# A change to a kernel

A Trainium2 kernel in Tile. Each change is traced through the code before it is run; then its result is given, and at the end why.

## The inputs

The reference program's inputs, by name, type and shape:

~~~text
L0_attn_x: float32 [1, 2048, 512]
L0_attn_w_qkv: float32 [512, 1536]
L0_attn_w_out: float32 [512, 512]
L0_attn_q_gain: float32 [16]
L0_ffn_gate_w: float32 [512, 8]
L0_ffn_w_gate: float32 [8, 512, 352]
L0_ffn_w_up: float32 [8, 512, 352]
L0_ffn_w_down: float32 [8, 352, 512]
L0_ffn_sw_gate: float32 [512, 704]
L0_ffn_sw_up: float32 [512, 704]
L0_ffn_sw_down: float32 [704, 512]
~~~

## The kernel

This version passes the check below. Parts that the changes do not touch are left out, as marked.

~~~python
from contextlib import ExitStack
import numpy as np
import concourse.bass as bass
import concourse.tile as tile
from concourse import mybir
from concourse.masks import make_causal_mask, make_identity
from concourse._compat import with_exitstack
F32 = mybir.dt.float32
AF = mybir.ActivationFunctionType
ALU = mybir.AluOpType
AX = mybir.AxisListType
PSUM = bass.MemoryType.PSUM
P = 128
S = 2048
DM = 512
NH = 16
HD = 32
NC = DM // P
QB = 512
NB = S // QB
NT = S // P
TPB = QB // P
NE = 8
HE = 352
EPS_QK = 1e-6
EPS_LN = 1e-5
MASKED = -1e30
GAIN_MAX = 40.0
def rope_table():
    half = HD // 2
    inv_freq = np.float32(10000.0) ** (-np.arange(half, dtype=np.float32) / np.float32(half))
    theta = np.arange(S, dtype=np.float32)[:, None] * inv_freq[None, :]
    return np.concatenate([np.cos(theta), np.sin(theta)], axis=1).astype(np.float32)
# ... lines 34 to 36 left out
):
    nc = tc.nc
    with (
        tc.tile_pool(name="fconst", bufs=1) as fc,
        tc.tile_pool(name="f1", bufs=1) as f1,
        tc.tile_pool(name="f2", bufs=2) as f2,
        tc.tile_pool(name="f3", bufs=3) as f3,
        tc.tile_pool(name="fps_s", bufs=2, space=PSUM) as ps_s,
        tc.tile_pool(name="fps_av", bufs=1, space=PSUM) as ps_av,
        tc.tile_pool(name="fps_m", bufs=3, space=PSUM) as ps_m,
    ):
        ones = fc.tile([P, 32], F32, name="ones")
        nc.gpsimd.memset(ones, 1.0)
        KV, Q, PR = 7, 4, 3
        taken = [0]
        def carve(n, c):
            taken[0] += n
            return mem[:, taken[0] - n : taken[0]].rearrange("p (c m) -> p c m", c=c)
# ... lines 55 to 63 left out
        def psum(name):
            if scores_idle[0]:
                lone[0] += 1
                if lone[0] % 7 in (3, 5):
                    lone[1] = ps_s.tile([P, 2, QB], F32, tag="s", name=name)
                    return lone[1][:, 0, :]
                if lone[0] % 7 in (4, 6):
                    return lone[1][:, 1, :]
            return ps_m.tile([P, QB], F32, tag="m", name=name)
        due = {}
        now = [0]
        def later(k, what):
            due.setdefault(now[0] + k, []).append(what)
        def x_transposed(t):
            def step():
                pst = psum(f"fps_xT{t}")
                for c in range(NC):
                    nc.tensor.transpose(pst[:, c * P : (c + 1) * P], xs[t][:, c * P : (c + 1) * P], ident)
                nc.scalar.copy(xT[:, t, :], pst)
            return [step]
# ... lines 84 to 87 left out
            def part(cs):
                if not ps:
                    ps.append(psum(f"fps_qkv{u}_{tl}")[:, 0 : 3 * P].rearrange("p (s m) -> p s m", s=3))
                for c in cs:
                    nc.tensor.matmul(
                        ps[0],
                        xT[:, t, c * P : (c + 1) * P],
                        wq_sb[c].rearrange("p (s m) -> p s m", s=3)[:, :, g * P : (g + 1) * P],
                        start=(c == 0),
                        stop=(c == NC - 1),
                    )
            def first():
                part((0, 1))
            def second():
                part((2, 3))
                nc.scalar.copy(qk_at[u % 2][:, tl, :].rearrange("p (s m) -> p s m", s=2), ps[0][:, 0:2, :])
                nc.scalar.copy(v_at[u % KV][:, tl, :], ps[0][:, 2, :])
                if tl == TPB - 1:
                    norm_rope(u)
            return [first, second]
        def norm_rope(u):
# ... lines 109 to 112 left out
            rn = small.tile([P, 2 * NH], F32, tag="rn", name=f"frn{u}")
# ... lines 114 to 122 left out
            def squares():
                nc.scalar.activation(sq, flat, AF.Square)
            def lengths():
                nc.vector.tensor_reduce(rn, sq.rearrange("p (h d) -> p h d", d=HD), AX.X, ALU.add)
            seed = []
            def roots():
                seed.append(inv_sqrt_seed(nc, small, rn, EPS_QK, f"frn{u}"))
            def scale():
                inv_sqrt_step(nc, small, rn, rn, EPS_QK, seed[0], f"frn{u}")
                gains4 = gain[:, 4 * g : 4 * g + 4].unsqueeze(1).to_broadcast([P, TPB, 4])
                nc.vector.tensor_tensor(rn4[:, :, 0, :], rn4[:, :, 0, :], gains4, ALU.mult)
                nc.vector.tensor_tensor(heads, heads, rn.unsqueeze(2).to_broadcast([P, 2 * NH, HD]), ALU.mult)
# ... lines 135 to 158 left out
        EARLY = 2
        def qk_transposed(u, s):
            def step():
                psr = psum(f"fps_qkT{u}_{s}")
                for tl in range(TPB):
                    nc.tensor.transpose(
                        psr[:, tl * P : (tl + 1) * P], qk_at[u % 2][:, tl, s * P : (s + 1) * P], ident
                    )
                dst = q_at[u % Q] if s == 0 else k_at[u % KV].rearrange("p t m -> p (t m)")
                if s == 0:
                    nc.vector.tensor_copy(dst, psr)
                else:
                    nc.scalar.copy(dst, psr)
                ready.add((u, s))
            return step
        res = {}
        def fetch(t):
            res[t] = f3.tile([P, DM], F32, tag="res", name=f"fres{t}")
            nc.sync.dma_start(res[t], x[0, t * P : (t + 1) * P, :])
        def project(t):
            ps = []
            def part(gs):
                if not ps:
                    ps.append(psum(f"fps_o{t}"))
                for g in gs:
                    nc.tensor.matmul(
                        ps[0], xs[t][:, g * P : (g + 1) * P], wo_sb[:, g, :], start=(g == 0), stop=(g == NC - 1)
                    )
            def first():
                part((0, 1))
            def second():
# ... lines 190 to 192 left out
                stats = small.tile([P, 6], F32, tag="ln_stats", name=f"fstats{t}")
                nc.vector.bn_stats(stats, r)
                mv = small.tile([P, 2], F32, tag="ln_mv", name=f"fmv{t}")
                nc.vector.bn_aggr(mv, stats)
                seed = []
                def normed():
                    rstd = small.tile([P, 1], F32, tag="ln_rstd", name=f"frstd{t}")
                    inv_sqrt_step(nc, small, rstd, mv[:, 1:2], EPS_LN, seed[0], f"fln{t}")
                    nc.vector.tensor_scalar(xs[t], r, mv[:, 0:1], rstd, ALU.subtract, ALU.mult)
                    nc.sync.dma_start(x1d[t * P : (t + 1) * P, :], xs[t])
                    shorts.append((now[0] + 1, gate_transposed(t), None))
                    if t + 2 < NT:
                        fetch(t + 2)
# ... lines 206 to 208 left out
        def gate_transposed(t):
            def step():
                psx = psum(f"fps_x1T{t}")
                for c in range(NC):
                    nc.tensor.transpose(psx[:, c * P : (c + 1) * P], xs[t][:, c * P : (c + 1) * P], ident)
                x1T = x1T_at[t]
                nc.scalar.copy(x1T, psx)
                x1T_done(t, x1T)
                shorts.insert(0, (now[0] + 1, gate(t, x1T), None))
            return step
        def gate(t, x1T):
            def step():
                pg = psum(f"fps_gate{t}")
                for c in range(NC):
                    nc.tensor.matmul(
                        pg[:, 0:NE], x1T[:, c * P : (c + 1) * P], gw[:, c, :], start=(c == 0), stop=(c == NC - 1)
                    )
                nc.vector.tensor_copy(logits[:, t, :], pg[:, 0:NE])
            return step
        units = [(g, b, kt) for g in range(NC) for b in range(NB) for kt in range(TPB * (b + 1))]
        NU = len(units)
# ... lines 230 to 233 left out
        def offset(n):
            g, b, kt = units[n]
            return max(0, kt * P - b * QB)
        pss = {}
        def scores(n):
# ... lines 239 to 241 left out
            pss[n] = [ps_s.tile([P, 2, QB], F32, tag="s", name=f"fps_s{n}_{j}") for j in range(2)]
# ... lines 243 to 251 left out
        def exps(n, j):
            off = offset(n)
            nc.scalar.activation(
                pr_at[n % PR][:, 2 * j : 2 * j + 2, off:], pss[n][j][:, :, off:], AF.Exp, bias=neg_gmax
            )
            if j == 1:
                del pss[n]
        def causal(n):
            g, b, kt = units[n]
            if kt >= b * TPB:
                off = offset(n)
                d = pr_at[n % PR][:, :, off : off + P]
                nc.gpsimd.affine_select(d, d, [[0, 4], [1, P]], ALU.is_ge, 0.0, base=0, channel_multiplier=-1)
        def sums(n):
# ... lines 266 to 270 left out
            if kt == 1:
                accs[g, b] = (
                    f2.tile([P, 3, QB], F32, tag="acc3", name=f"facc3_{g}_{b}"),
                    f2.tile([P, 1, QB], F32, tag="acc1", name=f"facc1_{g}_{b}"),
# ... lines 275 to 282 left out
        def values(n):
# ... lines 284 to 286 left out
            if kt == 0:
                avs[g, b] = ps_av.tile([P, QB], F32, tag="av", name=f"fps_av{g}_{b}")
# ... lines 289 to 296 left out
            if kt == TPB * b + TPB - 1:
                y = f2.tile([P, QB], F32, tag="y", name=f"fy{g}_{b}")
                nc.scalar.copy(y, avs.pop((g, b)))
                shorts.insert(0, (now[0] + 1, normalize(g, b, y), None))
        def normalize(g, b, y):
            def step():
                pm = psum(f"fps_sum{g}_{b}")
                for i in range(4):
                    acc = accs[g, b][i // 3]
                    nc.tensor.matmul(pm[32 * i : 32 * i + 32, :], ones, acc[:, i % 3, :], start=True, stop=True)
                del accs[g, b]
                rec = f1.tile([P, QB], F32, tag="rec", name=f"frec{g}_{b}")
                nc.scalar.activation(rec, pm, AF.Ln)
                nc.scalar.activation(rec, rec, AF.Exp, scale=-1.0)
                later(1, lambda: divide(rec, pm))
            def divide(rec, pm):
                nc.vector.tensor_tensor(pm, pm, rec, ALU.mult)
                nc.vector.scalar_tensor_tensor(rec, pm, -2.0, rec, ALU.add, ALU.mult)
                by_tile = lambda a: a.rearrange("p (t m) -> p t m", t=TPB)
                nc.vector.scalar_tensor_tensor(
                    xa[:, b * TPB : (b + 1) * TPB, g * P : (g + 1) * P], by_tile(y), -1.0, by_tile(rec), ALU.mult, ALU.mult
                )
                if g == NC - 1:
                    if b == 0:
                        fetch(0)
                        fetch(1)
                    queue.extend((None, project(b * TPB + tl)) for tl in range(TPB))
# ... lines 324 to 329 left out
        def may_start(u, n):
            if u is None:
                return True
            old = u - KV
            return (u < 2 or (u - 2, 1) in ready) and (old < 0 or n - 2 > last_of[old // NB * NB + NB - 1])
        def long_step(n):
            if not running:
                if not queue or not may_start(queue[0][0], n):
                    return False
                running.extend(queue.pop(0)[1])
            running.pop(0)()
            if not running and not read and (not queue or queue[0][0] is None):
                read.append(n)
                x_is_read()
            return True
        def short_step(n):
            for i, (at, step, u) in enumerate(shorts):
                if at <= n and (u is None or u < Q or n > last_of[u - Q]):
                    del shorts[i]
                    step()
                    return True
            return False
        with tc.manual_schedule():
            tiles = [(u, tl) for u in range(NB) for tl in range(TPB)]
            def tile_step(i):
                if i + 2 < NT:
                    x_transposed(i + 2)[0]()
                for step in qkv(*tiles[i]):
                    step()
# ... lines 359 to 372 left out
            while n < NU + 2 or queue or running or shorts or due:
# ... lines 374 to 387 left out
                if n < NT - EARLY * TPB:
                    tile_step(n + EARLY * TPB)
                else:
                    long_step(n)
                if 0 <= n - 2 < NU:
# ... lines 393 to 399 left out
EW = 2 * NC * HE + 3 * DM
NTILES = (2 * S + NE * (P - 1)) // P
I32 = mybir.dt.int32
def load_expert(nc, dst, g_src, u_src, d_src):
    n = NC * HE
    full = HE // P
    nc.sync.dma_start(dst[:, 0:n].rearrange("p (c h) -> p c h", c=NC), g_src.rearrange("(c p) h -> p c h", p=P))
    nc.sync.dma_start(dst[:, n : 2 * n].rearrange("p (c h) -> p c h", c=NC), u_src.rearrange("(c p) h -> p c h", p=P))
    d = dst[:, 2 * n :].rearrange("p (c m) -> p c m", c=3)
    nc.sync.dma_start(d[:, 0:full, :], d_src[0 : full * P, :].rearrange("(c p) m -> p c m", p=P))
    nc.sync.dma_start(d[0 : HE - full * P, full, :], d_src[full * P : HE, :])
def inv_sqrt(nc, pool, dst, src, eps, name):
    n = src.shape[-1]
    y = pool.tile([P, n], F32, tag=f"is_y{n}", name=f"{name}_y")
    w = pool.tile([P, n], F32, tag=f"is_w{n}", name=f"{name}_w")
    nc.vector.tensor_scalar(src, src, eps, None, ALU.add)
    nc.vector.tensor_scalar(y.bitcast(I32), src.bitcast(I32), -0.5, float(0x5F3759DF), ALU.mult, ALU.add)
    for i in range(3):
        nc.vector.tensor_tensor(w, src, y, ALU.mult)
        nc.vector.scalar_tensor_tensor(w, w, -0.5, y, ALU.mult, ALU.mult)
        nc.vector.scalar_tensor_tensor(dst if i == 2 else y, w, 1.5, y, ALU.add, ALU.mult)
def inv_sqrt_seed(nc, pool, src, eps, name):
    n = src.shape[-1]
    y = pool.tile([P, n], F32, tag=f"is_y{n}", name=f"{name}_y")
    nc.scalar.activation(y, src, AF.Ln, bias=eps)
    nc.scalar.activation(y, y, AF.Exp, scale=-0.5)
    return y
def inv_sqrt_step(nc, pool, dst, src, eps, y, name):
    n = src.shape[-1]
    w = pool.tile([P, n], F32, tag=f"is_w{n}", name=f"{name}_w")
    nc.vector.scalar_tensor_tensor(w, src, eps, y, ALU.add, ALU.mult)
    nc.vector.scalar_tensor_tensor(w, w, -0.5, y, ALU.mult, ALU.mult)
    nc.vector.scalar_tensor_tensor(dst, w, 1.5, y, ALU.add, ALU.mult)
def shared_parts(shared):
    full = 2 * HE // P * P
    cut = lambda lo, n, c: shared[:, lo : lo + n].rearrange("p (c h) -> p c h", c=c)
    n = NC * full
    return cut(0, n, NC), cut(n, n, NC), cut(2 * n, NC * P, NC), cut(2 * n + NC * P, (full // P + 1) * DM, full // P + 1)
def load_shared_expert(nc, shared, sw_gate, sw_up, sw_down):
    wg, wu, wm, wd = shared_parts(shared)
    full = 2 * HE // P * P
    half = P // 2
    by_chunk = lambda a: a.rearrange("(c p) h -> p c h", p=P)
    nc.sync.dma_start(wg, by_chunk(sw_gate[:, 0:full]))
    nc.sync.dma_start(wu, by_chunk(sw_up[:, 0:full]))
    nc.sync.dma_start(wm[:, :, 0:half], by_chunk(sw_gate[:, full:]))
    nc.sync.dma_start(wm[:, :, half:], by_chunk(sw_up[:, full:]))
    nc.sync.dma_start(wd[:, 0 : full // P, :], by_chunk(sw_down[0:full, :]))
    nc.sync.dma_start(wd[half:, full // P, :], sw_down[full:, :])
def gate_logits(tc, xs, gw, logits, ident, x1T_place, x1T_done):
    nc = tc.nc
    with tc.tile_pool(name="ps_gl", bufs=2, space=PSUM) as ps_gl:
        for t in range(NT):
            pst = ps_gl.tile([P, DM], F32, tag="x", name=f"ps_glT{t}")
            for c in range(NC):
                nc.tensor.transpose(pst[:, c * P : (c + 1) * P], xs[t][:, c * P : (c + 1) * P], ident)
            x1T = x1T_place(t)
            nc.scalar.copy(x1T, pst)
            x1T_done(t, x1T)
            pg = ps_gl.tile([P, NE], F32, tag="g", name=f"ps_gl{t}")
# ... lines 460 to 462 left out
def sparse_moe(tc, big, shared, xs, ident, logits, w_gate, w_up, w_down, x1d, x1Td, x1T_kept, idxd, yd, accd, out):
    nc = tc.nc
    NHC = (HE + P - 1) // P
    widths = [min(P, HE - c * P) for c in range(NHC)]
    with (
        tc.tile_pool(name="mconst", bufs=1) as mc,
        tc.tile_pool(name="m1", bufs=1) as m1,
        tc.tile_pool(name="m2", bufs=2) as m2,
        tc.tile_pool(name="m4", bufs=4) as m4,
        tc.tile_pool(name="m5", bufs=5) as m5,
        tc.tile_pool(name="ps_x", bufs=1, space=PSUM) as ps_x,
        tc.tile_pool(name="ps_gu", bufs=2, space=PSUM) as ps_gu,
        tc.tile_pool(name="ps_h", bufs=1, space=PSUM) as ps_h,
        tc.tile_pool(name="ps_d", bufs=2, space=PSUM) as ps_d,
    ):
        ones = mc.tile([P, P], F32, name="mones")
        nc.gpsimd.memset(ones, 1.0)
        lent_early = big[:, 5 * EW + NT // 2 * DM : 6 * EW]
        before = lent_early[:, 0:P]
        nc.gpsimd.affine_select(before, ones, [[1, P]], ALU.is_gt, 0.0, base=0, channel_multiplier=-1)
        rank = lent_early[:, P : 2 * P].rearrange("p (t e) -> p t e", t=NT)
        for e in range(NE):
            nc.gpsimd.memset(rank[:, :, e : e + 1], float(NE - e))
        table = mc.tile([P, NTILES], I32, name="table")
        nc.gpsimd.iota(table, [[P, NTILES]], base=0, channel_multiplier=0)
        tile_starts = mc.tile([P, NTILES], F32, name="tile_starts")
        nc.vector.tensor_copy(tile_starts, table)
        number = mc.tile([P, NT], I32, name="number")
        nc.gpsimd.iota(number, [[P, NT]], base=0, channel_multiplier=1)
        rows_of = mc.tile([P, NTILES], I32, name="rows_of")
        taken = [(NE - 1) * EW]
        def lent(n):
            taken[0] += n
            return big[:, taken[0] - n : taken[0]]
        CH = 6
        BT = 2
        W = BT * P
        def hidden(a):
            return a.rearrange("p (c m) -> p c m", c=CH)
        hid_lent = [hidden(lent(CH * W)) for _ in range(2)]
        spare = m1.tile([P, CH * W], F32, name="spare")
        def layer_norm(dst, src, name):
            stats = m2.tile([P, 6], F32, tag="ln_stats", name=f"stats{name}")
            nc.vector.bn_stats(stats, src)
            mv = m2.tile([P, 2], F32, tag="ln_mv", name=f"mv{name}")
            nc.vector.bn_aggr(mv, stats)
            rstd = m2.tile([P, 1], F32, tag="ln_rstd", name=f"rstd{name}")
            inv_sqrt(nc, m2, rstd, mv[:, 1:2], EPS_LN, f"ln{name}")
            nc.vector.tensor_scalar(dst, src, mv[:, 0:1], rstd, ALU.subtract, ALU.mult)
        def by_expert(name):
            return lent(NT * NE).rearrange("p (t e) -> p t e", t=NT)
        sc = by_expert("sc")
        def wide(a):
            return a.unsqueeze(2).to_broadcast([P, NT, NE])
        def reduced(src, op, name):
            r = mc.tile([P, NT], F32, name=name)
            nc.vector.tensor_reduce(r, src, AX.X, op)
            return r
        nc.vector.tensor_tensor(sc, logits, wide(reduced(logits, ALU.max, "lmax")), ALU.subtract)
        nc.scalar.activation(sc, sc, AF.Exp)
        rsum = mc.tile([P, NT], F32, name="rsum")
        nc.vector.reciprocal(rsum, reduced(sc, ALU.add, "lsum"))
        nc.vector.tensor_tensor(sc, sc, wide(rsum), ALU.mult)
        hots, tops = [], []
# ... lines 527 to 543 left out
        pc = ps_h.tile([P, 2, NE * NT], F32, tag="h", name="ps_count")
        def count():
            nc.tensor.matmul(pc[:, 0, :], before, flat, start=True, stop=True)
            nc.tensor.matmul(pc[:, 1, :], ones, flat, start=True, stop=True)
        slot_i = mc.tile([P, 2, NT], I32, name="slot_i")
        upto_flat = lent(NE * NT)
        slot_f, of_tile_f = (lent(2 * NT).rearrange("p (k t) -> p k t", k=2) for _ in range(2))
        def place():
            tot = sc.rearrange("p t e -> p (t e)")
            nc.vector.tensor_copy(tot, pc[:, 1, :])
            upto = upto_flat.rearrange("p (e t) -> p e t", e=NE)
            nc.vector.tensor_tensor_scan(
                upto_flat, chain.rearrange("p e t -> p (e t)"), tot, 0.0, ALU.mult, ALU.add
            )
            up_i = m1.tile([P, NE], I32, name="up_i")
            nc.vector.tensor_scalar(up_i, upto[:, :, NT - 1], float(P - 1), None, ALU.add)
            pos = upto
            nc.vector.tensor_tensor(upto_flat, pc[:, 0, :], upto_flat, ALU.add)
            nc.vector.tensor_tensor(upto_flat, upto_flat, tot, ALU.subtract)
            whole_i = m1.tile([P, NE], I32, name="whole_i")
            nc.vector.tensor_scalar(whole_i, up_i, 7, 7, ALU.arith_shift_right, ALU.logical_shift_left)
            whole = m1.tile([P, NE], F32, name="whole")
            nc.vector.tensor_copy(whole, whole_i)
            ends = m1.tile([P, NE], F32, name="ends")
            nc.vector.tensor_tensor_scan(ends, ones[:, 0:NE], whole, 0.0, ALU.mult, ALU.add)
            first = m1.tile([P, NE], F32, name="first_slot")
            nc.vector.tensor_tensor(first, ends, whole, ALU.subtract)
            nc.vector.tensor_tensor(pos, pos, first.unsqueeze(2).to_broadcast([P, NE, NT]), ALU.add)
            slot = slot_f
            for k in range(2):
                mine = chain
                nc.vector.tensor_tensor(mine, pos, by_e[k], ALU.mult)
                nc.vector.tensor_reduce(slot[:, k, :], mine.rearrange("p e t -> p t e"), AX.X, ALU.add)
            nc.vector.tensor_copy(slot_i, slot)
            of_tile = m1.tile([P, 2, NT], I32, name="of_tile")
            nc.vector.tensor_scalar(of_tile, slot_i, 7, None, ALU.arith_shift_right)
            nc.vector.tensor_copy(of_tile_f, of_tile)
            nc.vector.tensor_scalar(slot, slot, float(NTILES), None, ALU.mult)
            nc.vector.scalar_tensor_tensor(slot, of_tile_f, float(1 - P * NTILES), slot, ALU.mult, ALU.add)
            at = m1.tile([P, 2, NT], I32, name="slot_at")
            nc.vector.tensor_copy(at, slot)
            past = m5.tile([P, DM], F32, tag="row", name="past")[:, 0 : NTILES * (NE - 1)]
            past = past.rearrange("p (i e) -> p i e", i=NTILES)
            nc.vector.tensor_tensor(
                past,
                ends[:, 0 : NE - 1].unsqueeze(1).to_broadcast([P, NTILES, NE - 1]),
                tile_starts.unsqueeze(2).to_broadcast([P, NTILES, NE - 1]),
                ALU.is_le,
            )
            expert = tile_starts
            nc.vector.tensor_reduce(expert, past, AX.X, ALU.add)
            nc.vector.tensor_scalar(table, expert, float(EW), None, ALU.mult)
            stores = []
            for t in range(NT):
                for k in range(2):
                    store = nc.gpsimd.indirect_dma_start(
                        idxd,
                        bass.IndirectOffsetOnAxis(ap=at[:, k, t : t + 1], axis=0),
                        number[:, t : t + 1],
                        None,
                    )
                    for other in stores:
                        tc.declare_no_dep(store.ins, other.ins, reason="no two tokens have the same slot")
                    stores.append(store)
            nc.gpsimd.dma_start(rows_of, idxd.rearrange("(p i) o -> p (i o)", i=NTILES))
        def load_routed(e):
            load_expert(nc, big[:, e * EW : (e + 1) * EW], w_gate[e], w_up[e], w_down[e])
        HALF = NT // 2
        NBL = NT // BT
        wg, wu, wm, wd = shared_parts(shared)
        hids, held = {}, {}
        def block_of_x(b):
            if b < NBL // 2:
                a = x1T_kept[:, b * BT * DM : (b + 1) * BT * DM]
            else:
                n = b - NBL // 2
                a = spare[:, 0 : BT * DM] if n == 0 else big[:, (n - 1) * BT * DM : n * BT * DM]
            return a
        def read_block(b):
            n = b - NBL // 2
            nc.sync.dma_start(block_of_x(b), x1Td[:, n * BT * DM : (n + 1) * BT * DM])
        def hid_of(b):
            if b == NBL // 2 - 1:
                return hidden(spare[:, :])
            if b < NBL // 2:
                return hid_lent[b % 2]
            return hidden(big[:, (3 * BT * DM + b % 2 * CH * W) :][:, 0 : CH * W])
        def shared_up(b, j):
            x = block_of_x(b).rearrange("p (t c m) -> p t c m", t=BT, c=NC)
            hid = hid_of(b)
            name = f"s{b}_{j}"
            def product(tag, w, lo):
                ps = ps_gu.tile([P, W], F32, tag=tag, name=f"ps_{tag}{name}")
                for c in range(NC):
                    nc.tensor.matmul(
                        ps.rearrange("p (t m) -> p t m", t=BT),
                        w[:, c, lo : lo + P],
                        x[:, :, c, :],
                        start=(c == 0),
                        stop=(c == NC - 1),
                    )
                return ps
            if j < CH - 1:
                pg = product("g", wg, j * P)
                act = m2.tile([P, HE], F32, tag="h", name=f"act{name}")[:, 0:W]
                nc.scalar.activation(act, pg, AF.Silu)
                pu = product("u", wu, j * P)
                nc.vector.tensor_tensor(hid[:, j, :], pu, act, ALU.mult)
            else:
                half = P // 2
                pm = product("u", wm, 0)
                act = m2.tile([P, HE], F32, tag="h", name=f"act{name}")[:, 0:W]
                nc.scalar.activation(act[half:, :], pm[:half, :], AF.Silu)
                nc.vector.tensor_tensor(hid[half:, j, :], pm[half:, :], act[half:, :], ALU.mult)
        def shared_down(b, done):
            hid = hid_of(b)
            for tl in range(BT):
                t = b * BT + tl
                pd = ps_d.tile([P, DM], F32, tag="d", name=f"ps_ds{t}")
                for j in range(CH):
                    lo = 0 if j < CH - 1 else P // 2
                    nc.tensor.matmul(
                        pd,
                        hid[lo:, j, tl * P : (tl + 1) * P],
                        wd[lo:, j, :],
                        start=(j == 0),
                        stop=(j == CH - 1),
                    )
                done(t, pd)
        DIRECT = 2 * BT
        def row_of(t):
            if t < DIRECT:
                held[t] = xs[t]
            else:
                held[t] = m5.tile([P, DM], F32, tag="row", name=f"x1_{t}")
                nc.sync.dma_start(held[t], x1d[t * P : (t + 1) * P, :])
        def first_done(t, pd):
            x1 = held.pop(t)
            acc = m5.tile([P, DM], F32, tag="row", name=f"acc{t}") if t < DIRECT else x1
            nc.vector.tensor_tensor(acc, pd, x1, ALU.add)
            nc.sync.dma_start(accd[t * P : (t + 1) * P, :], acc)
        class Tile:
            pass
        def fetch(i):
            if i < NTILES:
                r = m5.tile([P, DM], F32, tag="row", name=f"rows{i}")
                nc.gpsimd.indirect_dma_start(
                    r, None, x1d, bass.IndirectOffsetOnAxis(ap=rows_of[:, i : i + 1], axis=0)
                )
                fetched[i] = r
        fetched = {}
        def transposed(i):
            src = fetched.pop(i)
            pst = ps_x.tile([P, NC, P], F32, tag="x", name=f"ps_xT{i}")
            for c in range(NC):
                nc.tensor.transpose(pst[:, c, :], src[:, c * P : (c + 1) * P], ident)
            xT = m2.tile([P, NC, P], F32, tag="xT", name=f"xT{i}")
            nc.any.tensor_copy(xT, pst)
            return xT
        def hidden_transposed(i, h):
            ph = ps_h.tile([P, NHC, P], F32, tag="h", name=f"ps_hT{i}")
            for c, w in enumerate(widths):
                nc.tensor.transpose(ph[:w, c, :], h[:, c * P : c * P + w], ident)
            hT = m2.tile([P, NHC, P], F32, tag="hT", name=f"hT{i}")
            nc.any.tensor_copy(hT[:, 0 : NHC - 1, :], ph[:, 0 : NHC - 1, :])
            nc.any.tensor_copy(hT[: widths[-1], NHC - 1, :], ph[: widths[-1], NHC - 1, :])
            return hT
        def down(i, hT, at_e):
            pd = ps_d.tile([P, DM], F32, tag="d", name=f"ps_dr{i}")
            for c, w in enumerate(widths):
                nc.tensor.matmul(
                    pd,
                    hT[:w, c, :],
                    big[:w, bass.ds(at_e + (2 * NC * HE + c * DM), DM)],
                    start=(c == 0),
                    stop=(c == NHC - 1),
                )
            y = m4.tile([P, DM], F32, tag="y", name=f"y{i}")
            nc.any.tensor_copy(y, pd)
            nc.sync.dma_start(yd[i * P : (i + 1) * P, :], y)
        def with_experts(t, acc):
            for k in range(2):
                y = m4.tile([P, DM], F32, tag="y", name=f"y{k}_{t}")
                nc.gpsimd.indirect_dma_start(
                    y, None, yd, bass.IndirectOffsetOnAxis(ap=slot_i[:, k, t : t + 1], axis=0)
                )
                nc.vector.scalar_tensor_tensor(acc, y, tops[k][:, t : t + 1], acc, ALU.mult, ALU.add)
        def finish(t, acc):
            layer_norm(acc, acc, t)
            nc.sync.dma_start(out[0, t * P : (t + 1) * P, :], acc)
        def read_rows(b):
            for t in range(b * BT, (b + 1) * BT):
                row_of(t)
            for t in range(b * BT - HALF, (b + 1) * BT - HALF):
                held[t] = m5.tile([P, DM], F32, tag="row", name=f"old{t}")
                nc.sync.dma_start(held[t], accd[t * P : (t + 1) * P, :])
        def early_rows(t):
            with_experts(t, held[t])
        def old_rows(t):
            acc = held.pop(t)
            with_experts(t, acc)
            finish(t, acc)
        def second_done(t, pd):
            acc = held.pop(t)
            nc.vector.tensor_tensor(acc, pd, acc, ALU.add)
            finish(t, acc)
        with tc.manual_schedule(engines={mybir.EngineType.PE, mybir.EngineType.SP}):
            loads = {(0, 0): 0, (0, 3): 1, (1, 0): 2, (1, 3): 3, (2, 0): 4, (2, 3): 6, (3, 1): 7, (3, 5): 5}
            for b in range(NBL // 2):
                for j in range(CH):
                    shared_up(b, j)
                    if j == 0:
                        if b > 0:
# ... lines 757 to 764 left out
            for i in range(3):
                fetch(i)
            xT = transposed(0)
            shared_down(NBL // 2 - 1, first_done)
            read_block(NBL // 2)
            prev = None
            for i in range(NTILES):
                fetch(i + 3)
                at_e = nc.tensor.value_load(table[0:1, i : i + 1], min_val=0, max_val=(NE - 1) * EW)
                gu = []
                for kind, at in (("g", 0), ("u", NC * HE)):
                    ps = ps_gu.tile([P, HE], F32, tag=kind, name=f"ps_{kind}r{i}")
                    for c in range(NC):
                        nc.tensor.matmul(
                            ps,
                            xT[:, c, :],
                            big[:, bass.ds(at_e + (at + c * HE), HE)],
                            start=(c == 0),
                            stop=(c == NC - 1),
                        )
                    if kind == "g":
                        h = m2.tile([P, HE], F32, tag="h", name=f"h{i}")
                        nc.scalar.activation(h, ps, AF.Silu)
                        if prev is not None:
                            hT = hidden_transposed(prev[0], prev[1])
                        if i + 1 < NTILES:
                            next_xT = transposed(i + 1)
                    else:
                        nc.vector.tensor_tensor(h, ps, h, ALU.mult)
                if prev is not None:
                    down(prev[0], hT, prev[2])
                prev = (i, h, at_e)
                xT = next_xT
            work = {}
            for b in range(NBL // 2, NBL):
                first = b * BT
                work[b] = [lambda t=first + k: early_rows(t) for k in range(BT)]
                work[b] += [lambda t=first - HALF + k: old_rows(t) for k in range(BT)]
            for b in range(NBL // 2, NBL):
                for j in range(CH):
                    shared_up(b, j)
                    if j == 0:
                        if b == NBL // 2:
                            hT = hidden_transposed(prev[0], prev[1])
                            down(prev[0], hT, prev[2])
                        else:
                            shared_down(b - 1, second_done)
                        read_rows(b)
                        if b + 1 < NBL:
                            read_block(b + 1)
                    elif work[b]:
                        work[b].pop(0)()
            shared_down(NBL - 1, second_done)
def general_attention(tc, mem, more, x1d, xs, wq_sb, wo_sb, gain, rope_sb, ident, pow_mh, layer_norm, small):
    nc = tc.nc
    with (
        tc.tile_pool(name="aconst2", bufs=1) as ac,
        tc.tile_pool(name="pp", bufs=6) as pp,
        tc.tile_pool(name="ps_s", bufs=5, space=PSUM) as ps_s,
        tc.tile_pool(name="ps_av", bufs=1, space=PSUM) as ps_av,
        tc.tile_pool(name="ps_m", bufs=2, space=PSUM) as ps_m,
    ):
        mask = ac.tile([P, P], F32, name="mask")
# ... lines 828 to 831 left out
        ] for i in range(2))
        def turn(at, n, t, w):
            return more[:, at + t % n * w : at + (t % n + 1) * w]
        sq_at = mem[:, 2 * NB * NC * QB : 2 * NB * NC * QB + 2 * DM]
        qks, qTs = {}, {}
        def qkv(t):
            b, tl = divmod(t, TPB)
            pst = ps_m.tile([P, QB], F32, tag="m", name=f"ps_xT{t}")
            for c in range(NC):
                nc.tensor.transpose(pst[:, c * P : (c + 1) * P], xs[t][:, c * P : (c + 1) * P], ident)
            xT = turn(0, 2, t, DM).rearrange("p (c m) -> p c m", c=NC)
            nc.vector.tensor_copy(xT.rearrange("p c m -> p (c m)"), pst)
            qk = turn(2 * DM, 2, t, 2 * DM)
            for s in range(3):
                psq = ps_m.tile([P, QB], F32, tag="m", name=f"ps_qkv{t}_{s}")
                for c in range(NC):
                    nc.tensor.matmul(
                        psq,
                        xT[:, c, :],
                        wq_sb[c][:, s * DM : (s + 1) * DM],
                        start=(c == 0),
                        stop=(c == NC - 1),
                    )
                dst = qk[:, s * DM : (s + 1) * DM] if s < 2 else vn[b][:, tl, :]
                nc.scalar.copy(dst, psq)
            sq = sq_at
            nc.gpsimd.tensor_tensor(sq, qk, qk, ALU.mult)
            rn = small.tile([P, 2 * NH], F32, tag="rn", name=f"rn{t}")
            nc.vector.tensor_reduce(rn, sq.rearrange("p (h d) -> p h d", d=HD), AX.X, ALU.add)
            nc.gpsimd.tensor_scalar(rn, rn, EPS_QK, None, ALU.add)
            nc.gpsimd.tensor_tensor(rn, rn, pow_mh, ALU.pow)
            nc.gpsimd.tensor_tensor(rn[:, 0:NH], rn[:, 0:NH], gain, ALU.mult)
# ... lines 864 to 880 left out
        def qk_transposed(t):
            b, tl = divmod(t, TPB)
            qk = qks.pop(t)
            qTs[t] = turn(6 * DM, 3, t, DM).rearrange("p (c m) -> p c m", c=NC)
            for s, dst in ((0, qTs[t]), (1, kT[b][:, :, tl * P : (tl + 1) * P])):
                psr = ps_m.tile([P, NC, P], F32, tag="m", name=f"ps_qkT{t}_{s}")
                for g in range(NC):
                    at = s * DM + g * P
                    nc.tensor.transpose(psr[:, g, :], qk[:, at : at + P], ident)
                nc.vector.tensor_copy(dst, psr)
        sums, yT, avs = {}, {}, {}
        def probabilities(t, g, i):
            b, tl = divmod(t, TPB)
            r = slice(32 * i, 32 * i + 32)
            if i == 0:
                sums[t, g] = small.tile([P, 4, NB], F32, tag="sums", name=f"sums{t}_{g}")
            mx = small.tile([P, NB], F32, tag="mx", name=f"mx{t}_{g}_{i}")
            st = []
            for j in range(b + 1):
                w = QB if j < b else (tl + 1) * P
                ps = ps_s.tile([P, QB], F32, tag="s", name=f"ps_s{t}_{g}_{i}_{j}")
# ... lines 902 to 911 left out
            if b > 0:
                nm = small.tile([P, 1], F32, tag="nm", name=f"nm{t}_{g}_{i}")
# ... lines 914 to 916 left out
            for j, (ps, w) in enumerate(st):
                e = pp.tile([P, QB], F32, tag="p", name=f"p{t}_{g}_{i}_{j}")
# ... lines 919 to 923 left out
        def values(t, g, i, pr):
            b, tl = divmod(t, TPB)
            h = 4 * g + i
            if i == 0:
                avs[t, g] = ps_av.tile([P, P], F32, tag="av", name=f"ps_av{t}_{g}")
            av = avs[t, g]
            for j, (e, w) in enumerate(pr):
                pm = ps_m.tile([P, QB], F32, tag="m", name=f"ps_pT{t}_{g}_{i}_{j}")
                for at in range(0, w, P):
                    nc.tensor.transpose(pm[:, at : at + P], e[:, at : at + P], ident)
                pT = pp.tile([P, QB], F32, tag="pT", name=f"pT{t}_{g}_{i}_{j}")
# ... lines 935 to 948 left out
            rec = small.tile([P, 4], F32, tag="rec", name=f"rec{t}_{g}")
# ... lines 950 to 954 left out
            wide = small.tile([P, 4, HD], F32, tag="wide", name=f"wide{t}_{g}")
            nc.gpsimd.tensor_copy(wide, rec.unsqueeze(2).to_broadcast([P, 4, HD]))
            pm = ps_m.tile([P, QB], F32, tag="m", name=f"ps_rec{t}_{g}")
            nc.tensor.transpose(pm[:, 0:P], wide.rearrange("p h d -> p (h d)"), ident)
            recT = small.tile([P, P], F32, tag="recT", name=f"recT{t}_{g}")
            nc.any.tensor_copy(recT, pm[:, 0:P])
            nc.vector.tensor_tensor(yT[t][:, g, :], avs.pop((t, g)), recT, ALU.mult)
        def project(t):
            y = yT.pop(t)
            po = ps_m.tile([P, QB], F32, tag="m", name=f"ps_o{t}")
            for c in range(NC):
                nc.tensor.matmul(po, y[:, c, :], wo_sb[:, c, :], start=(c == 0), stop=(c == NC - 1))
            nc.vector.tensor_tensor(xs[t], po, xs[t], ALU.add)
            layer_norm(xs[t], xs[t])
            nc.sync.dma_start(x1d[t * P : (t + 1) * P, :], xs[t])
# ... lines 970 to 973 left out
        last = None
# ... lines 975 to 1006 left out
):
    nc = tc.nc
    const = ctx.enter_context(tc.tile_pool(name="const", bufs=1))
    small = ctx.enter_context(tc.tile_pool(name="small", bufs=4))
    nc.scalar.preload_act_table_set("natural_log_exp_and_others")
    ident = const.tile([P, P], F32, name="ident")
    make_identity(nc, ident)
    pow_mh = const.tile([P, 32], F32, name="pow_mh")
    nc.gpsimd.memset(pow_mh, -0.5)
    big = const.tile([P, NE * EW], F32, name="big")
    shared = const.tile([P, 2 * EW], F32, name="shared")
    gw = const.tile([P, NC, NE], F32, name="gw")
    logits = const.tile([P, NT, NE], F32, name="logits")
    taken = [NE * EW]
    def carve(n):
        taken[0] -= n
        return big[:, taken[0] : taken[0] + n]
    xa = carve(NT * DM).rearrange("p (t m) -> p t m", t=NT)
    xs = [xa[:, t, :] for t in range(NT)]
    dram = ctx.enter_context(tc.tile_pool(name="dram", bufs=1, space=bass.MemoryType.DRAM))
    x1d = dram.tile([S, DM], F32, name="x1d")
    x1Td = dram.tile([P, NT // 2 * DM], F32, name="x1Td")
    idxd = dram.tile([NTILES * P, 1], I32, name="idxd")
    yd = dram.tile([NTILES * P, DM], F32, name="yd")
    accd = dram.tile([S // 2, DM], F32, name="accd")
    x1T_kept = big[:, 5 * EW : 5 * EW + NT // 2 * DM]
    def x1T_done(t, a):
        n = t - NT // 2
        if n >= 0:
            nc.sync.dma_start(x1Td[:, n * DM : (n + 1) * DM], a)
    def layer_norm(dst, src):
        stats = small.tile([P, 6], F32, tag="ln_stats", name="ln_stats")
        nc.vector.bn_stats(stats, src)
        mv = small.tile([P, 2], F32, tag="ln_mv", name="ln_mv")
        nc.vector.bn_aggr(mv, stats)
        rstd = small.tile([P, 1], F32, tag="ln_rstd", name="ln_rstd")
        nc.gpsimd.tensor_scalar(rstd, mv[:, 1:2], EPS_LN, None, ALU.add)
        nc.gpsimd.tensor_tensor(rstd, rstd, pow_mh[:, 0:1], ALU.pow)
        nc.vector.tensor_scalar(dst, src, mv[:, 0:1], rstd, ALU.subtract, ALU.mult)
    def load_shared():
        load_shared_expert(nc, shared, sw_gate, sw_up, sw_down)
    with tc.tile_pool(name="aconst", bufs=1) as ac, tc.tile_pool(name="asmall", bufs=3) as asmall:
        gain = ac.tile([P, NH], F32, name="gain")
        nc.sync.dma_start(gain, q_gain.partition_broadcast(P))
        wq_sb = [carve(3 * DM) for _ in range(NC)]
        def load_x(b):
            for t in range(b * TPB, (b + 1) * TPB):
                nc.sync.dma_start(xs[t], x[0, t * P : (t + 1) * P, :])
        def load_w(g):
            cols = slice(g * P, (g + 1) * P)
            for c in range(NC):
                nc.sync.dma_start(
                    wq_sb[c].rearrange("p (s m) -> p s m", s=3)[:, :, cols],
                    w_qkv[c * P : (c + 1) * P, :].rearrange("p (s m) -> p s m", s=3)[:, :, cols],
                )
# ... lines 1062 to 1066 left out
        rope_sb = ac.tile([P, NT, HD], F32, name="rope_sb")
# ... lines 1068 to 1075 left out
        zero = ac.tile([P, NTILES], I32, name="zero")
# ... lines 1077 to 1079 left out
        gabs = ac.tile([P, NH], F32, name="gabs")
        nc.vector.scalar_tensor_tensor(gabs, gain, -1.0, gain, ALU.mult, ALU.max)
        neg_gmax = ac.tile([P, 1], F32, name="neg_gmax")
        nc.vector.tensor_reduce(neg_gmax, gabs, AX.X, ALU.max, negate=True)
        small_gain = ac.tile([P, 1], F32, name="small_gain")
        nc.vector.tensor_scalar(small_gain, neg_gmax, -GAIN_MAX, None, ALU.is_ge)
        choice = ac.tile([P, 1], mybir.dt.int32, name="choice")
# ... lines 1087 to 1099 left out
            def x1T_place(t):
                n = t if t < NT // 2 else t % 4
                return (x1T_kept if t < NT // 2 else mem)[:, n * DM : (n + 1) * DM]
            gate_logits(tc, xs, gw, logits, ident, x1T_place, x1T_done)
    sparse_moe(tc, big, shared, xs, ident, logits, w_gate, w_up, w_down, x1d, x1Td, x1T_kept, idxd, yd, accd, out)
_INS = [
# ... lines 1106 to 1117 left out
_OUTS = [((1, S, DM), "float32")]
def kernel(**inputs):
# ... lines 1120 to 1128 left out
    for name, a in given.items():
        arrays[f"in_{name}_dram"] = a
        args.append(
            nc.dram_tensor(f"in_{name}_dram", a.shape, _mybir.dt.from_np(a.dtype), kind="ExternalInput").ap()
        )
    for i, (shape, dtype) in enumerate(_OUTS):
        dt = _mybir.dt.from_np(_np.dtype(dtype))
        args.append(nc.dram_tensor(f"out_{i}_dram", shape, dt, kind="ExternalOutput").ap())
# ... lines 1137 to 1142 left out
~~~

## The check

Each version is built for the chip and then run in the instruction-level simulator with its race detector on. The run must end, and the outputs must be finite and agree with the reference within bounds. A version can fail by a data race, a semaphore race, a deadlock, NaN or inf, wrong values, a read of memory that it has not written, or a refusal by the build. The simulator fills memory that was never written with NaN and refuses most reads of bytes that still belong to an earlier tile. Tile gives a tile its slot at its first write; tiles of one tag take their slots in the order in which the code first writes them, while other ready work may be reordered; a deadlock over slots is found when the kernel is built.

## Change 1, to the kernel above

~~~diff
--- before.py
+++ after.py
@@ -399,6 +399,7 @@
                 n += 1
 EW = 2 * NC * HE + 3 * DM
 NTILES = (2 * S + NE * (P - 1)) // P
+USUAL = 2 * S // P + NE // 2
 I32 = mybir.dt.int32
 def load_expert(nc, dst, g_src, u_src, d_src):
     n = NC * HE
@@ -523,6 +524,10 @@
         rsum = mc.tile([P, NT], F32, name="rsum")
         nc.vector.reciprocal(rsum, reduced(sc, ALU.add, "lsum"))
         nc.vector.tensor_tensor(sc, sc, wide(rsum), ALU.mult)
+        blank = m5.tile([P, DM], F32, tag="row", name="blank")
+        nc.gpsimd.memset(blank, 0.0)
+        for i in range(USUAL, NTILES):
+            nc.sync.dma_start(yd[i * P : (i + 1) * P, :], blank)
         hots, tops = [], []
         for k in range(2):
             hot = by_expert(f"hot{k}")
@@ -546,6 +551,8 @@
             nc.tensor.matmul(pc[:, 0, :], before, flat, start=True, stop=True)
             nc.tensor.matmul(pc[:, 1, :], ones, flat, start=True, stop=True)
         slot_i = mc.tile([P, 2, NT], I32, name="slot_i")
+        many_i = mc.tile([P, 1], I32, name="many_i")
+        more = many_i[0:1, 0:1]
         upto_flat = lent(NE * NT)
         slot_f, of_tile_f = (lent(2 * NT).rearrange("p (k t) -> p k t", k=2) for _ in range(2))
         def place():
@@ -569,6 +576,9 @@
             first = m1.tile([P, NE], F32, name="first_slot")
             nc.vector.tensor_tensor(first, ends, whole, ALU.subtract)
             nc.vector.tensor_tensor(pos, pos, first.unsqueeze(2).to_broadcast([P, NE, NT]), ALU.add)
+            many = m1.tile([P, 1], F32, name="many")
+            nc.vector.tensor_scalar(many, ends[:, NE - 1 : NE], float(USUAL * P), None, ALU.is_gt)
+            nc.vector.tensor_copy(many_i, many)
             slot = slot_f
             for k in range(2):
                 mine = chain
@@ -685,12 +695,9 @@
         class Tile:
             pass
         def fetch(i):
-            if i < NTILES:
-                r = m5.tile([P, DM], F32, tag="row", name=f"rows{i}")
-                nc.gpsimd.indirect_dma_start(
-                    r, None, x1d, bass.IndirectOffsetOnAxis(ap=rows_of[:, i : i + 1], axis=0)
-                )
-                fetched[i] = r
+            r = m5.tile([P, DM], F32, tag="row", name=f"rows{i}")
+            nc.gpsimd.indirect_dma_start(r, None, x1d, bass.IndirectOffsetOnAxis(ap=rows_of[:, i : i + 1], axis=0))
+            fetched[i] = r
         fetched = {}
         def transposed(i):
             src = fetched.pop(i)
@@ -747,7 +754,8 @@
             acc = held.pop(t)
             nc.vector.tensor_tensor(acc, pd, acc, ALU.add)
             finish(t, acc)
-        with tc.manual_schedule(engines={mybir.EngineType.PE, mybir.EngineType.SP}):
+        in_order = lambda: tc.manual_schedule(engines={mybir.EngineType.PE, mybir.EngineType.SP})
+        with in_order():
             loads = {(0, 0): 0, (0, 3): 1, (1, 0): 2, (1, 3): 3, (2, 0): 4, (2, 3): 6, (3, 1): 7, (3, 5): 5}
             for b in range(NBL // 2):
                 for j in range(CH):
@@ -767,34 +775,48 @@
             xT = transposed(0)
             shared_down(NBL // 2 - 1, first_done)
             read_block(NBL // 2)
-            prev = None
-            for i in range(NTILES):
-                fetch(i + 3)
-                at_e = nc.tensor.value_load(table[0:1, i : i + 1], min_val=0, max_val=(NE - 1) * EW)
-                gu = []
-                for kind, at in (("g", 0), ("u", NC * HE)):
-                    ps = ps_gu.tile([P, HE], F32, tag=kind, name=f"ps_{kind}r{i}")
-                    for c in range(NC):
-                        nc.tensor.matmul(
-                            ps,
-                            xT[:, c, :],
-                            big[:, bass.ds(at_e + (at + c * HE), HE)],
-                            start=(c == 0),
-                            stop=(c == NC - 1),
-                        )
-                    if kind == "g":
-                        h = m2.tile([P, HE], F32, tag="h", name=f"h{i}")
-                        nc.scalar.activation(h, ps, AF.Silu)
-                        if prev is not None:
-                            hT = hidden_transposed(prev[0], prev[1])
-                        if i + 1 < NTILES:
-                            next_xT = transposed(i + 1)
-                    else:
-                        nc.vector.tensor_tensor(h, ps, h, ALU.mult)
-                if prev is not None:
-                    down(prev[0], hT, prev[2])
-                prev = (i, h, at_e)
-                xT = next_xT
+            def routed(todo, first_xT):
+                prev, xT = None, first_xT
+                for i in todo:
+                    if i + 3 in todo:
+                        fetch(i + 3)
+                    at_e = nc.tensor.value_load(table[0:1, i : i + 1], min_val=0, max_val=(NE - 1) * EW)
+                    for kind, at in (("g", 0), ("u", NC * HE)):
+                        ps = ps_gu.tile([P, HE], F32, tag=kind, name=f"ps_{kind}r{i}")
+                        for c in range(NC):
+                            nc.tensor.matmul(
+                                ps,
+                                xT[:, c, :],
+                                big[:, bass.ds(at_e + (at + c * HE), HE)],
+                                start=(c == 0),
+                                stop=(c == NC - 1),
+                            )
+                        if kind == "g":
+                            h = m2.tile([P, HE], F32, tag="h", name=f"h{i}")
+                            nc.scalar.activation(h, ps, AF.Silu)
+                            if prev is not None:
+                                hT = hidden_transposed(prev[0], prev[1])
+                            if i + 1 in todo:
+                                next_xT = transposed(i + 1)
+                        else:
+                            nc.vector.tensor_tensor(h, ps, h, ALU.mult)
+                    if prev is not None:
+                        down(prev[0], hT, prev[2])
+                    prev = (i, h, at_e)
+                    xT = next_xT
+                return prev
+            prev = routed(range(USUAL), xT)
+            shared_up(NBL // 2, 0)
+            hT = hidden_transposed(prev[0], prev[1])
+            down(prev[0], hT, prev[2])
+        needed = nc.values_load(more, min_val=0, max_val=1, skip_runtime_bounds_check_because="it is a comparison")
+        with tc.If(needed > 0), in_order():
+            for i in range(USUAL, NTILES):
+                fetch(i)
+            last = routed(range(USUAL, NTILES), transposed(USUAL))
+            hT = hidden_transposed(last[0], last[1])
+            down(last[0], hT, last[2])
+        with in_order():
             work = {}
             for b in range(NBL // 2, NBL):
                 first = b * BT
@@ -802,12 +824,10 @@
                 work[b] += [lambda t=first - HALF + k: old_rows(t) for k in range(BT)]
             for b in range(NBL // 2, NBL):
                 for j in range(CH):
-                    shared_up(b, j)
+                    if (b, j) != (NBL // 2, 0):
+                        shared_up(b, j)
                     if j == 0:
-                        if b == NBL // 2:
-                            hT = hidden_transposed(prev[0], prev[1])
-                            down(prev[0], hT, prev[2])
-                        else:
+                        if b > NBL // 2:
                             shared_down(b - 1, second_done)
                         read_rows(b)
                         if b + 1 < NBL:
~~~

### Trace

**Step 1. Hunks in order.**
- `USUAL = 2 * S // P + NE // 2` is a new constant.
- `blank` is a new m5 tile, tag "row", with a gpsimd memset and sync DMAs into `yd` tiles USUAL..NTILES-1.
- `many_i` ([P,1] I32, pool mc) and the slice `more` are new.
- `place()` gains `many` (m1), an `is_gt` against `ends[:, NE-1:NE]`, and a copy into `many_i`.
- `fetch` loses its bound on `i`.
- `in_order` names the manual schedule, which is opened several times.
- The routed loop becomes `routed(todo, first_xT)`. It runs over 0..USUAL-1, then `shared_up(4, 0)` and the last `down`. The remainder runs inside `tc.If(needed > 0)`.
- The final loop skips `shared_up(4, 0)` and the trailing `down`.

**Step 2. Constants.** NTILES = (4096 + 8·127)//128 = 5112//128 = 39. USUAL = 32 + 4 = 36. The optional tiles are 36, 37 and 38. `ends[:, 7]` is the padded row count, at most 39·128 = 4992. Tile 36 holds rows exactly when that count exceeds 4608, which is `float(USUAL * P)`. All values are multiples of 128 below 2^24, so the comparison is exact and no boundary case is lost.

**Step 3. Who writes the flag before it is read?** `tensor_scalar(many, ..., ALU.is_gt)` gives 1.0 or 0.0 on VectorE. `tensor_copy(many_i, many)` converts it to an integer, and `values_load(more, ...)` reads partition 0. `ends` is written by the scan earlier in `place()`. The call site of `place()` is in the omitted lines 757 to 764, but `rows_of`, which the same function fills, is already needed by the printed `fetch(0)`. The flag is therefore traced before the load, and Tile orders that read after the write. The operands are SBUF tiles on VectorE, which is legal.

**Step 4. Routed loop, first part.** Rows 0, 1 and 2 are fetched beforehand.
- i=0: `3 in range(36)`, so row 3 is fetched. The products use `xT` of tile 0, `prev` is None, and `transposed(1)` runs.
- i=17: row 20 is fetched, tile 16's hidden is transposed, `transposed(18)` runs, then `down(16)`.
- i=33: 36 is not in the range, so nothing is fetched.
- i=35: no next transpose occurs. `next_xT` keeps an old value that is assigned but not used again.

`fetched` is empty at the end, so the removed bound in `fetch` cannot let 39 through.

**Step 5. Routed loop, optional part.** Rows 36, 37 and 38 are fetched. `transposed(36)` pops row 36. At i=36, 39 is outside the range, and `next_xT` is tile 37. At i=37 it is tile 38. At i=38 no transpose follows. `down(36)` runs at i=37, `down(37)` at i=38, and `down(38)` after the call. Every tile has one `yd` store by `down`, and no Python variable is undefined.

**Step 6. Can the "row" slots jam?** There are five. `blank` is written by gpsimd with no input and released by three DMAs that wait on nothing later, so `past` and later rows are not held up by it. At the If, rows 33 to 35 have been consumed by their transposes. Three rows inside fit in five. `read_rows(4)` then takes four, as the loop body later does. No cycle appears.

**Step 7. Moved `shared_up(4, 0)`: does it overwrite live expert weights?** EW = 2816 + 1536 = 4352. `hid_of(4)` is `big[:, 3072:4608]`, and j=0 writes columns 3072..3327, inside expert 0's down weights. `down(35)` and the conditional tiles still read `big` afterwards. Each token chooses two different experts, so no expert holds more than 2048 rows, or 16 tiles. Expert 0 therefore covers at most tiles 0..15. Tile 35 and above never select offset 0. `table` counts the ends that are ≤ the tile start, so empty tiles select expert 7. The overwritten weights are dead by then.

In the other direction, the If's dynamic matmuls only read `big`, so hid columns survive until `shared_down(4)`. The remaining `shared_up(4, 1..5)` writes come after the If, as does `read_block(5)` into `big[:, 0:1024]`. Block 4's x is in `spare`, loaded by `read_block(4)` after `shared_down(3)` has read the hidden values there.

**Step 8. `yd` contents with the branch skipped.** Tiles 0..35 are stored by `down`, and 36..38 by the `blank` DMAs. The gathers index through `slot_i`, whose values stay below `ends[7]` ≤ 4608 in that case. The zero rows are initialised but unused. With the branch taken, the sync stores of 36..38 overwrite the zeros. Both writes name the same DRAM tile, so Tile tracks the write-after-write dependency, and the later gathers depend on both. The Trainium skill says DMAs on one queue are not ordered by issue and need the completion semaphore; Tile generates that wait.

**Step 9. m2 "h" slots and PSUM.** At `shared_up(4, 0)`, h35 holds one of two slots. h34 was read by its transpose during i=35, so `act` can take the other. h35 goes free after `hidden_transposed(35)`. PSUM: ps_x 1, ps_gu 2 tags × 2 = 4, ps_h 1, ps_d 2, for eight banks, unchanged. `down` finishes its accumulation group before the If, and no open group crosses it. Each group begins with `start=True`.

**Step 10. Space.** Growth is `many_i` and `many`, 32 bytes each after padding. `blank` reuses an existing tag. Large terms: big 139264, shared 34816, const 1280, m5 10240, m4 8192, spare 6144, m2's large tags 2816+4096+3072 = 9984, total 209920 of about 212992. The printed small tiles of mc, m1, m2 and the outer pool add about 2500. That leaves a few hundred bytes, less whatever the omitted lines 527 to 543 allocate. The 64 bytes probably fit, but the total cannot be closed fully.

**Step 11. The conditional itself.** Tile treats an If as a discrete scheduling unit, and tiles created inside it are all consumed inside it. `at_e` registers are loaded and used on the same side: `prev` for tile 35 is finished before the If. SP and PE orders are stated separately in the three `in_order()` scopes, and no instruction in an earlier scope needs one in a later scope.

**Step 12. Weighing.** No certain fault was found. The riskiest new access is the early hidden write over expert 0's down weights ahead of the conditional reads, closed by the 16-tile bound per expert. Next are the narrow space margin and the build's handling of slots across the If. The forecast is a pass.

Verdict before the run: it passes the check (chance of passing: 75 in 100).

### Result

The version passed the check. It also gave the right result on a Trainium2 chip.

## Why change 1 passed

A near version deadlocked:

~~~text
DeadlockException: Deadlock detected!
Tile h36_19007 (needed by I-18971, BassTileConditionalBlock from kernel.py::806) is waiting for a slot of tag 'h' of pool 'm2' (bufs=2); only 1 of that tag's slots is held (by h35_18941), but this control-flow block can't start until as many are free as its body uses.
If the tiles on a line above must be live at the same time, raise bufs= for their tag or give some of them another tag.
  line 1152, in kernel: with _tile.TileContext(nc) as tc:
~~~

From that version to this one:

~~~diff
--- before.py
+++ after.py
@@ -525,4 +525,8 @@
         nc.vector.reciprocal(rsum, reduced(sc, ALU.add, "lsum"))
         nc.vector.tensor_tensor(sc, sc, wide(rsum), ALU.mult)
+        blank = m5.tile([P, DM], F32, tag="row", name="blank")
+        nc.gpsimd.memset(blank, 0.0)
+        for i in range(USUAL, NTILES):
+            nc.sync.dma_start(yd[i * P : (i + 1) * P, :], blank)
         hots, tops = [], []
         for k in range(2):
@@ -803,4 +807,7 @@
                 return prev
             prev = routed(range(USUAL), xT)
+            shared_up(NBL // 2, 0)
+            hT = hidden_transposed(prev[0], prev[1])
+            down(prev[0], hT, prev[2])
         needed = nc.values_load(more, min_val=0, max_val=1, skip_runtime_bounds_check_because="it is a comparison")
         with tc.If(needed > 0), in_order():
@@ -818,10 +825,8 @@
             for b in range(NBL // 2, NBL):
                 for j in range(CH):
-                    shared_up(b, j)
+                    if (b, j) != (NBL // 2, 0):
+                        shared_up(b, j)
                     if j == 0:
-                        if b == NBL // 2:
-                            hT = hidden_transposed(prev[0], prev[1])
-                            down(prev[0], hT, prev[2])
-                        else:
+                        if b > NBL // 2:
                             shared_down(b - 1, second_done)
                         read_rows(b)
~~~

The place most likely to break is the `h` tag of pool m2, with `bufs=2`. Inside `tc.If(needed > 0)` tiles 36, 37 and 38 each take an `h`, and h36 still awaits its transposes when h37 is written, so the body uses both slots.

In the near version tile 35's `hidden_transposed` and `down` stood in the final loop, after the If. The message matches: h36 waits, only 1 slot is held, by h35, and the block "can't start until as many are free as its body uses". h35's last reader stood behind the block that waited for h35's slot, a cycle. That rule comes from the message.

Here `hT = hidden_transposed(prev[0], prev[1])` and `down(prev[0], hT, prev[2])` come before `values_load`, so h35 is released. The `act` of the early `shared_up(NBL // 2, 0)` also uses tag `h`, but the multiply beside it reads it before the If.

That early `shared_up` writes columns 3072 to 3327, in expert 0's down weights. With two different experts per token, expert 0 has at most 16 tiles, so tiles 35 to 38 do not select it.

The `blank` stores define `yd` tiles 36 to 38 when the branch is skipped. The near version lacked them; what that would have done is not run.

The trace in hindsight. The forecast was right. Step 9 decided it, with "h35 goes free after `hidden_transposed(35)`", and step 11 added that `prev` for tile 35 is finished before the If. Neither counted that the block needs both `h` slots free at its start; step 6 made that count only for tag "row" (three of five). Step 12 ranked the early hidden write highest and left slots across the If as a doubt. The pass settles that doubt and the space margin of step 10, which left-out lines kept open. Step 7's two different experts per token also rested on left-out lines.

To carry over. When part of a loop moves into a conditional block in Tile, count for each tag the slots that the tiles first written in the body use, and check that as many are free when the block starts: a tile written before the block whose last reader stands after it, and cannot be reordered ahead of it, keeps its slot.
